# A change to a kernel

A Trainium2 kernel in raw Bass. Each change is traced through the code before it is run; then its result is given, and at the end why.

## The inputs

From the reference program:

~~~python
kernel_name = 'mk_gnn_ffn_d2_gnn_r16_70a71f'
~~~

The reference program's inputs, by name, type and shape:

~~~text
x: float32 [6250, 256]
src: int32 [100000]
dst: int32 [100000]
edge_attr_64: float32 [100000, 64]
L0_gnn_u: float32 [64, 128]
L0_gnn_W1: float32 [448, 512]
L0_gnn_b1: float32 [512]
L0_gnn_W2: float32 [512, 256]
L0_gnn_b2: float32 [256]
L0_ffn_Wr: float32 [256, 8]
L0_ffn_br: float32 [8]
L0_ffn_W1: float32 [8, 256, 512]
L0_ffn_b1: float32 [8, 512]
L0_ffn_W2: float32 [8, 512, 256]
L0_ffn_b2: float32 [8, 256]
L0_ffn_gamma: float32 [256]
L0_ffn_beta: float32 [256]
L1_gnn_W: float32 [256, 256]
L1_ffn_gate_w: float32 [256, 8]
L1_ffn_gate_b: float32 [8]
L1_ffn_w1: float32 [8, 256, 1024]
L1_ffn_b1: float32 [8, 1024]
L1_ffn_w2: float32 [8, 1024, 256]
L1_ffn_b2: float32 [8, 256]
~~~

## The kernel

This version passes the check below. Parts that the changes do not touch are left out, as marked.

~~~python
import concourse.bass as bass
from concourse import mybir
from contextlib import ExitStack
NODES, EDGES, D, DE, DG = 6250, 100000, 256, 64, 128
P = 125
T, ET = NODES // P, EDGES // P
GT = 2
G, N = T // GT, GT * P
EB = 10
B = ET // EB
K = 5
HID0, HID1, HID2 = 512, 512, 1024
E, CAP = 8, 977
SLOTS = 1000
ST = SLOTS // P
# ... lines 16 to 21 left out
TB = -(-NODES // BR)
# ... lines 23 to 28 left out
ND = 5
# ... lines 30 to 47 left out
NB = NODES + 128
# ... lines 49 to 66 left out
XW = D + 3
EPS = 1e-5
FMAX = 3.4028234663852886e38
class Steps:
    def __init__(self, sem=None):
        self.sem, self.base, self.k = sem, 0, 0
    def up(self):
        self.k += 1
        return 1
    def value(self):
        return self.base + self.k
def in_turns(eng, steps, body, total, head, tail, unit, first=0):
    per = 0
    for g in range(first, first + head):
        had = steps.value()
        body(g)
        per = steps.value() - had
    start = steps.value()
    with eng.Fori((first + head) // unit, (total - tail) // unit) as i:
        for s in range(unit):
            g = i * unit + s
            steps.base, steps.k = start + (g - first - head) * per, 0
            body(g, s)
            assert steps.k == per
    steps.base, steps.k = start + (total - tail - first - head) * per, 0
# ... lines 92 to 100 left out
def build(nc, a, out):
    f32, f32r, bf16, i32, u32 = mybir.dt.float32, mybir.dt.float32r, mybir.dt.bfloat16, mybir.dt.int32, mybir.dt.uint32
    ALU, ACT, AX = mybir.AluOpType, mybir.ActivationFunctionType, mybir.AxisListType.X
    ctx = ExitStack()
    with ctx:
        def sb(name, shape, dt=f32):
            return ctx.enter_context(nc.sbuf_tensor(name, shape, dt))
        def sem(name):
            return ctx.enter_context(nc.semaphore(name))
        place = {}
        def area(name, shape):
            place[name] = -(-nc.sbuf_base // 32) * 32
            return sb(name, shape)
        def dram(name, rows, cols):
            return nc.dram_tensor(name, (rows, cols), f32, kind="Internal").ap()
        sorted_rows = [dram(f"sorted{c}", CG[c] * GA * BR, RW) for c in range(len(CB))]
        node_sum = [dram(f"node_sum{k}", NODES + P, D) for k in range(K)]
        hid_x = nc.dram_tensor("hid_x", (G, 128, 4 * N), f32, kind="Internal").ap()
        h_rows = dram("h_rows", NODES, D)
        h_parts = dram("h_parts", TB * BR, 2 * D)
        ends_kept = dram("ends_kept", P, 3 * ET)
        tab_kept = dram("tab_kept", BR, 2 * ND * TB + ND)
        sorted_ends = nc.dram_tensor("sorted_ends", (BR, 2, KS), f32, kind="Internal").ap()
        x3_rows = dram("x3_rows", NODES, XW)
        x_area = area("x", [128, T * D])
        x = x_area[0:P, :].rearrange("p (t d) -> p t d", t=T)
        big = area("big", [128, T * D])
        mid = area("mid", [128, 10240])
        hT = area("hT", [128, 2, 8, N])
        xg_area = area("xg", [P, 2 * GT * D])
        xg = xg_area[:, :].rearrange("p (s t d) -> p s t d", s=2, t=GT)
# ... lines 132 to 138 stand in the diff
        KEPT = 3 * ET
# ... lines 140 to 147 stand in the diff
        ones = ones_all[0:P, :]
        iota_f = sb("lo_iota", [128, 2 * P])
        lo_iota = iota_f[0:P, :]
        hi_iota = sb("hi_iota", [P, T])
        e_iota = sb("e_iota", [P, E])
        n_iota = sb("n_iota", [P, T])
        spare = sb("spare", [P, 1])
        not_first = sb("not_first", [P, P])
        dup = sb("dup", [P, 2, EB])
        windows = sb("windows", [1, 2 * B])
        met = sb("met", [P, 1])
        in_order = sb("in_order", [1, 1], i32)
        away = sb("away", [P, 2, EB])
        iota_i = sb("iota_i", [128, 2 * P], i32)
        neg_half = sb("neg_half", [P, T])
        stat = sb("stat", [P, 2, GT, 6])
        mv = sb("mv", [P, 2, GT, 2])
        var = sb("var", [P, 2, GT])
        rstd = sb("rstd", [P, 2, GT])
        stat2 = sb("stat2", [P, 2, GT, 6])
        mv2 = sb("mv2", [P, 2, GT, 2])
        var2 = sb("var2", [P, 2, GT])
        rstd2 = sb("rstd2", [P, 2, GT])
        stat5 = sb("stat5", [P, 5, 6])
        mv5 = sb("mv5", [P, 5, 2])
        mv1 = sb("mv1", [P, T, 2])
        rstd1 = sb("rstd1", [P, T])
        cnt = sb("cnt", [P, T])
# ... lines 176 to 186 left out
        rt_id = sb("rt_id", [1, E], u32)
# ... lines 188 to 202 left out
        rowb, o = cut(big, P, 0, 2 * EB * P)
        S, o = cut(big, P, o, 2 * EB * P)
        SL, o = cut(big, P, o, EB * P)
        SL = SL.rearrange("p (t q) -> p t q", t=EB)
        rowb = rowb.bitcast(i32).rearrange("p (s t q) -> p s t q", s=2, t=EB)
        S = S.rearrange("p (s t q) -> p s t q", s=2, t=EB)
        bk_count = big[0:P, 0:EB * max(CB) * TB]
        pos = big[0:P, 12000:12000 + ET]
        bk_hot = mid[0:P, 0:EB * max(CB) * TB // 2].bitcast(bf16)
        src_i = xTg[0:P, :, :, :].rearrange("p a c n -> p (a c n)")[:, 0:ET].bitcast(i32)
        src_hi = big[0:P, 11000:11000 + EB * max(CB)]
# ... lines 214 to 222 left out
        quo_i = quo_i.bitcast(i32)
        place_words, o = cut(ends, 1, o, WP * NGA)
        place_words = place_words.bitcast(i32)
        step_off, o = cut(ends, TB, o, 2)
        dst_i = big[0:P, 9800:9800 + DB * EB].bitcast(i32)
        dst_p = big[0:P, 10200:10200 + DB * EB]
        btab = big[:, 11200:11200 + 2 * ND * TB + ND]
        first_words = big[0:1, 11700:11700 + ND * TB].bitcast(i32)
        assert o <= 2 * 8 * N
        va = [area_.rearrange("p (t d) -> p t d", t=EB) for area_ in (
            yb[:, :, :, :].rearrange("p s t d -> p (s t d)")[:, 0:EB * RW], wk_area[0:P, 0:EB * RW],
            xh[:, :, :, :].rearrange("p s t d -> p (s t d)")[:, 0:EB * RW], mid[0:P, 9386:9386 + EB * RW])]
        to_row = [idx_a[:, 0, :], idx_a[:, 1, :], idx_b[:, 0, :], idx_b[:, 1, :]]
        rows2, o = cut(big, BR, 0, NS * GA * RW)
        node_hot, _ = cut(big, BR, o, 2 * GA * BR)
        rows2 = rows2.rearrange("p (s t d) -> p s t d", s=NS, t=GA)
        node_hot = node_hot.rearrange("p (s t q) -> p s t q", s=2, t=GA)
        ohl, o = cut(big, P, o, CT * P)
        ohh, o = cut(big, P, o, CT * T)
# ... lines 242 to 245 left out
        hl_i = mid[0:P, 2 * ET:3 * ET].bitcast(i32)
        hl_w = mid[0:P, 3 * ET:4 * ET]
        raw_i = mid[0:100, 7200:9200].bitcast(i32).rearrange("t (k c p) -> t k c p", k=2, c=8)
# ... lines 249 to 263 left out
        xnT = big[:, 0:2 * NODES].rearrange("p (c n) -> p c n", c=2)
# ... lines 265 to 281 left out
        acc = big[0:P, 0:T * D].rearrange("p (t d) -> p t d", t=T)
        accT = big[:, 0:2 * NB].rearrange("p (c n) -> p c n", c=2)
# ... lines 284 to 300 left out
        at_words, o = cut(hT_flat, 1, o, NHB)
        at_words = at_words.bitcast(i32)
        range_words, o = cut(hT_flat, 1, o, len(RANGES) + 1)
        range_words = range_words.bitcast(i32)
        assert o <= 4000
        kept_lo = xTg[:, :, :, :].rearrange("p a c n -> p (a c n)")[:, 0:KS]
        idx4 = idx_a[:, :, :].rearrange("p s (j k) -> p (s j) k", j=2)
        tab_in = ends[:, 2800:2800 + 2 * ND * TB + ND]
        near = ps[:, 6, 0:500]
        tab = mid[0:P, 0:2 * K * GT * D].rearrange("p (s k t d) -> p s k t d", s=2, k=K, t=GT)
        row3 = xg_area[:, 16 * T:(16 + XW - D) * T].rearrange("p (t c) -> p t c", t=T)
        lo_hot, o = cut(big, P, 0, 2 * EB * P)
        hi_hot, o = cut(big, P, o, 2 * EB * E * ST)
        lo_hot = lo_hot.rearrange("p (s t q) -> p s t q", s=2, t=EB)
        hi_hot = hi_hot.rearrange("p (s t q) -> p s t q", s=2, t=EB)
        slot_token, slot_none, slot_from, slot_to = (wk_area[0:P, k * E * ST:(k + 1) * E * ST] for k in range(4))
        slot_from, slot_to = slot_from.bitcast(u32), slot_to.bitcast(u32)
        gate = big[0:P, 8240:8240 + 10 * T * E].rearrange("p (k q) -> p k q", k=10)
        gate3 = gate.rearrange("p k (t e) -> p k t e", t=T)
        g50 = xg[:, :, :, :].rearrange("p s t d -> p (s t d)")[:, 0:16 * T].rearrange("p (k t) -> p k t", k=16)
        prob = row3[:, :, PROB - D]
        acc_gate = wk_area[0:P, 0:2 * T * E].rearrange("p (t c e) -> p t c e", t=T, c=2)
        x_gate = yb[:, :, :, :].rearrange("p s t d -> p (s t d)")[:, 0:T * E]
        x_now = xh[:, 0, 0, :]
        xT1 = ends[:, KEPT:KEPT + 2 * P].rearrange("p (c n) -> p c n", c=2)
        id_gw = hT_flat[:, 3608:3608 + 2 * IW].rearrange("p (c n) -> p c n", c=2)
        tile_end, gate_sum = g50[:, 14, 0:E], g50[:, 15, 0:E]
        from_idx = idx_a[:, :, 0:ST]
# ... lines 329 to 335 stand in the diff
        xT_lo = over("xT_lo", "x", 4000, [128, 2, 2, N])
        h_whole = x_area[:, 5000:5000 + 8 * N].rearrange("p (m n) -> p m n", m=8)
        w1_hi = [over("w1_hi0", "x", 7000, [128, 2, HID2]), over("w1_hi1", "big", XE, [128, 2, HID2])]
        w2_hi = [over("w2_hi0", "x", 7000 + 2 * HID2, [128, 8, D]), over("w2_hi1", "big", XE + 2 * HID2, [128, 8, D])]
        w1_lo = over("w1_lo", "mid", 0, [128, 2, 2, HID2])
        w2_lo = over("w2_lo", "mid", 4096, [128, 2, 8, D])
        xT_hi = over("xT_hi", "xTg", 0, [128, 2, 2, N])
        nanw = mid[0:P, 8192:8192 + 4 * GT * D].rearrange("p (k t d) -> p k t d", k=4, t=GT)
        x_in = a["x"].rearrange("(t p) d -> p t d", p=P)
        out_v = out.rearrange("(t p) d -> p t d", p=P)
        attr = [a["edge_attr_64"][CFIRST[c] * EB * P:(CLAST[c] + 1) * EB * P, :].rearrange("(p i) d -> p i d", p=P) for c in range(len(CB))]
        src_in = [a["src"][CFIRST[c] * EB * P:(CLAST[c] + 1) * EB * P].rearrange("(p i) -> p i", p=P) for c in range(len(CB))]
        dst_in = [a["dst"][CFIRST[c] * EB * P:(CLAST[c] + 1) * EB * P].rearrange("(p i) -> p i", p=P) for c in range(ND)]
        sorted_v = [t.rearrange("(p t) d -> p t d", p=BR) for t in sorted_rows]
        sorted_z = [t.rearrange("(p t) d -> p (t d)", p=BR) for t in sorted_rows]
        h_v = h_rows.rearrange("(t p) d -> p t d", p=P)
        hp_v = h_parts[0:NODES, :].rearrange("(t p) d -> p t d", p=P)
        ns_v = [t[0:NODES, :].rearrange("(t p) d -> p t d", p=P) for t in node_sum]
        x3_v = x3_rows.rearrange("(t p) d -> p t d", p=P)
        s_dve, s_pool = sem("dve_steps"), sem("pool_steps")
        s_raw, s_x, s_wA, s_cst, s_wB, s_b2r = sem("raw_ends_in"), sem("x_in"), sem("wA_in"), sem("small_in"), sem("wB_in"), sem("b2rows_in")
        s_start, s_zreg = sem("zeros_then_floats_set"), [sem(f"region_zeroed{k}") for k in range(5)]
        s_src = [sem(f"src_in{k}") for k in range(2)]
        s_hist, s_histp, s_pos, s_words = sem("bucket_args"), sem("bucket_products"), sem("positions_set"), sem("place_words_set")
        s_col, s_put = sem("low_column_set"), [sem(f"edge_rows_put{k}") for k in range(NV)]
        s_csel, s_cmm = sem("count_onehots_set"), sem("counts_in_psum")
        s_srow, s_hot2, s_a2 = [sem(f"sorted_rows_in{i}") for i in range(NS)], sem("node_onehots_set"), sem("bucket_sums_in_psum")
        s_const = sem("constants_set")
# ... lines 364 to 393 left out
        s_xe, s_wE = [sem(f"slot_rows_in{i}") for i in range(2)], [sem(f"wE_in{i}") for i in range(2)]
# ... lines 395 to 412 left out
        QN = E * ST // GT
        QE = ST // GT
        HALF = (2, 3, 6, 7)
        HALF0 = (2, 3, 6, 1)
        def chunk_of(b):
            return max(c for c in range(len(CB)) if CFIRST[c] <= b)
        def of_expert(e, es, j):
            return (e, es, j) if j < QE else (e + 1, 1 - es, j - QE)
        def weight_piece(k, w1_, w2_):
            return w1_[:, k, :] if k < 2 else w2_[:, 4 * (k - 2):4 * (k - 1), :]
        block = ctx.enter_context(nc.Block())
        @block.sync
        def _(sp):
            steps = Steps()
            def load_ends(c):
                sp.dma_start(src_i[:, CFIRST[c] * EB:(CLAST[c] + 1) * EB], src_in[c]).then_inc(s_src[min(c, 1)], 16)
                if c < ND:
                    sp.dma_start(dst_i[:, CFIRST[c] * EB:(CLAST[c] + 1) * EB], dst_in[c]).then_inc(s_src[min(c, 1)], 16)
            def load_block(b):
                c, k = chunk_of(b), b % NV
                if b >= NV:
                    sp.wait_ge(s_put[k], 16 * EB * (b // NV))
                i = (b - CFIRST[c]) * EB
                sp.dma_start(va[k][:, :, 0:DE], attr[c][:, i:i + EB, :]).then_inc(s_va[k], 16)
            def zero_region(c, j):
                sp.dma_start(sorted_z[c][:, j * GA * RW:(j + 1) * GA * RW], z[:, 0:GA * RW]).then_inc(s_zreg[ZSEM[c]], 16)
            def load_hidden(g, s=None):
                s = g % 2 if s is None else s
                if not (isinstance(g, int) and g < 2):
# ... lines 442 to 447 stand in the diff
            sp.wait_ge(s_zreg[0], 16 * CG[0])
            for b in range(1, NV):
                load_block(b)
            for j in range(ZHALF):
                zero_region(1, j)
            sp.dma_start(raw_i[:, 0], a["src"].rearrange("(c t p) -> t c p", c=8, p=P)).then_inc(s_raw, 16)
            sp.dma_start(raw_i[:, 1], a["dst"].rearrange("(c t p) -> t c p", c=8, p=P)).then_inc(s_raw, 16)
            sp.dma_start(h_parts[NODES:TB * BR, :], z[0:TB * BR - NODES, 0:2 * D]).then_inc(s_kept, 16)
            regions = [(c, j) for c in range(2, len(CB)) for j in range(CG[c])]
            for b in range(NV, B):
                load_block(b)
                for _ in range(1 + b % 2):
                    if regions:
                        zero_region(*regions.pop(0))
                if b == WEIGHTS_AT:
                    sp.wait_ge(s_rawT, 1)
                    w1 = a["L0_gnn_W1"]
                    sp.dma_start(wA1x, w1[0:D, :].rearrange("(c p) f -> p c f", p=128)).then_inc(s_wA, 16)
                    sp.dma_start(wU, w1[D + DE:D + DE + DG, :]).then_inc(s_wA, 16)
                    sp.dma_start(wA1e, w1[D:D + DE, :]).then_inc(s_wA, 16)
                    sp.dma_start(wA2, a["L0_gnn_W2"].rearrange("(c p) d -> p c d", p=128)).then_inc(s_wA, 16)
            sp.wait_ge(s_hxw, 16 * G)
            load_hidden(0)
            load_hidden(1)
            sp.wait_ge(s_sched, 1)
            sp.dma_start(ends_kept, ends[0:P, 0:KEPT]).then_inc(s_kept, 16)
            sp.dma_start(tab_kept, btab).then_inc(s_kept, 16)
            sp.wait_ge(s_kset, ND * TB)
# ... lines 476 to 543 left out
                    sp.dma_start(x3_v[p, n, 0:D], x[p, n, :]).then_inc(s_rows[s], 16)
                    sp.dma_start(out_v[p, n, :], x[p, n, :]).then_inc(s_base, 16)
            def load_weights(e, s):
                sp.dma_start(w1E[:, s], a["L1_ffn_w1"][bass.ds(e, 1)].rearrange("a (c p) f -> p (a c) f", p=128)).then_inc(s_wE[s], 16)
                sp.dma_start(w2E[:, s], a["L1_ffn_w2"][bass.ds(e, 1)].rearrange("a (c p) d -> p (a c) d", p=128)).then_inc(s_wE[s], 16)
            def load_biases(e, s):
                with nc.allow_non_contiguous_dma(reason="a bias as a column"):
                    sp.dma_start(b1E[:, s], a["L1_ffn_b1"][bass.ds(e, 1)].rearrange("a (c p) -> p (a c)", p=128)).then_inc(s_wE[s], 16)
                sp.dma_start(b2E[:, s], a["L1_ffn_b2"][bass.ds(e, 1)].rearrange("a d -> (a d)").partition_broadcast(P)).then_inc(s_wE[s], 16)
            sp.wait_ge(s_upd, UPD + 1)
            for e in range(2):
                load_weights(e, e)
            in_turns(sp, steps, store_x3, G, 2, 3, 2)
            for e in range(2):
                load_biases(e, e)
            sp.wait_ge(s_gate, 2)
            with nc.allow_non_contiguous_dma(reason="three columns of the experts' rows"):
                for p in ROW_PARTS:
                    sp.dma_start(x3_v[p, :, D:XW], row3[p]).then_inc(s_prob, 16)
            def load_expert(e, s=None):
                s = e % 2 if s is None else s
                sp.wait_ge(s_y5, (e - 1) * QE)
                load_weights(e, s)
                load_biases(e, s)
            in_turns(sp, steps, load_expert, E, 0, 2, 2, first=2)
            for s in range(2):
                sp.wait_ge(s_sc[s], 16 * GT * QN // 2)
            sp.wait_ge(s_base, PW * G)
# ... lines 572 to 578 stand in the diff
            def low_column(b):
                c, k, n = chunk_of(b), b % NV, slice(b * EB, (b + 1) * EB)
                if b == CFIRST[c]:
                    act.wait_ge(s_pos, c + 1)
                if b >= NV:
                    act.wait_ge(s_put[k], 16 * EB * (b // NV))
                act.activation(va[k][:, :, CW:CW + 1], src_lo[:, n].unsqueeze(2), ACT.Copy)
                if b < DB:
                    act.activation(va[k][:, :, CW + 1:RW], dst_p[:, n].unsqueeze(2), ACT.Copy)
                act.activation(to_row[k], pos[:, n], ACT.Copy).then_inc(s_col, 1)
            for b in range(NV):
                low_column(b)
            for j in range(ZHALF, CG[1]):
                act.dma_start(sorted_z[1][:, j * GA * RW:(j + 1) * GA * RW], z[:, 0:GA * RW]).then_inc(s_zreg[ZSEM[1]], 16)
            def row(name):
                return a[name].partition_broadcast(P)
            with nc.allow_non_contiguous_dma(reason="biases and u[0] as columns"):
                act.dma_start(b1A[:, :], a["L0_gnn_b1"].rearrange("(c p) -> p c", p=128)).then_inc(s_cst, 16)
                act.dma_start(u0[:, :], a["L0_gnn_u"][0:1, :].rearrange("a p -> p a")).then_inc(s_cst, 16)
            act.dma_start(b2A[:, :], row("L0_gnn_b2")).then_inc(s_cst, 16)
            act.dma_start(wr[:, :, :], a["L0_ffn_Wr"].rearrange("(c p) e -> p c e", p=128)).then_inc(s_cst, 16)
            act.dma_start(rt[:, 0, :], a["L0_ffn_br"].rearrange("(a e) -> a e", a=1)).then_inc(s_cst, 16)
            act.dma_start(gamma[:, :], row("L0_ffn_gamma")).then_inc(s_cst, 16)
            act.dma_start(beta[:, :], row("L0_ffn_beta")).then_inc(s_cst, 16)
            act.dma_start(wG[:, :, :], a["L1_gnn_W"].rearrange("(c p) e -> p c e", p=128)).then_inc(s_cst, 16)
            act.dma_start(gw[:, :, :], a["L1_ffn_gate_w"].rearrange("(c p) e -> p c e", p=128)).then_inc(s_cst, 16)
            act.dma_start(gb[:, :], row("L1_ffn_gate_b")).then_inc(s_cst, 16)
            for b in range(NV, XH_AT):
# ... lines 607 to 733 left out
            def ln1_again(g, s):
                if not (isinstance(g, int) and g < 2):
                    act.wait_ge(s_yr, YR + g - 1)
                for t in range(GT):
                    n = bass.ds(g * GT + t, 1)
                    i_ = act.activation(yb[:, s, t, :], x[:, n, :].rearrange("p a d -> p (a d)"), ACT.Identity, bias=ln1_bias[:, n], scale=rstd1[:, n])
# ... lines 740 to 872 left out
                        i_ = act.activation(h_whole[:, m, :], ps[:, HALF[i], m % 2 * N:(m % 2 + 1) * N], ACT.Relu, bias=b1E[:, es, m:m + 1])
                    i_.then_inc(s_h5e, 1)
                    if i:
                        hi(i - 1)
                hi(3)
            def expert(e, es=None):
                last = isinstance(e, int) and e == E - 1
                es = e % 2 if es is None else es
                for j in range(QE):
                    q, s = e * QE + j, j % 2
                    if not (last and j == QE - 1):
                        hidden5(q + 1, 1 - s, of_expert(e, es, j + 1)[1])
                    if not (last and j >= QE - 2):
                        T5_hi(q + 2, s)
                    if 1 <= j <= 2 and not last:
                        act.wait_ge(s_wE[1 - es], uses(e + 1, 1 - es, 64))
                        for k in range(2 * j - 2, 2 * j):
                            split_weights(e + 1, 1 - es, k)
            act.wait_ge(s_base, PW * G)
            for i in range(2):
                act.wait_ge(s_rows[i], PW * ((G + 1 - i) // 2))
            act.wait_ge(s_wE[0], 64)
            for k in range(4):
                split_weights(0, 0, k)
            T5_hi(0, 0)
            T5_hi(1, 1)
            hidden5(0, 0, 0)
            in_turns(act, steps, expert, E, 2, 2, 2)
# ... lines 901 to 911 stand in the diff
            pool.wait_ge(s_pool, steps.value())
            nc.gpsimd.affine_select(out=ident[:, :], in_=ident[:, :], compare_op=ALU.not_equal, fill=1.0, base=0,
                                    pattern=[[-1, 128]], channel_multiplier=1).then_inc(s_pool, steps.up())
            nc.gpsimd.affine_select(out=before[:, :], in_=before[:, :], compare_op=ALU.is_ge, fill=1.0, base=0,
                                    pattern=[[-1, P]], channel_multiplier=1).then_inc(s_pool, steps.up())
            nc.gpsimd.affine_select(out=not_first[:, :], in_=not_first[:, :], compare_op=ALU.is_ge, fill=1.0, base=0,
                                    pattern=[[1, P]], channel_multiplier=-1).then_inc(s_pool, steps.up())
            nc.gpsimd.tensor_copy(iota_f[:, :], iota_i[:, :]).then_inc(s_pool, steps.up())
            nc.gpsimd.tensor_copy(hi_iota[:, :], iota_i[0:P, 0:T]).then_inc(s_pool, steps.up())
            nc.gpsimd.tensor_copy(e_iota[:, :], iota_i[0:P, 0:E]).then_inc(s_pool, steps.up())
            pool.wait_ge(s_pool, steps.value())
            nc.gpsimd.iota(iota_i[:, 0:T], [[P, T]], base=0, channel_multiplier=1).then_inc(s_pool, steps.up())
            pool.wait_ge(s_pool, steps.value())
            nc.gpsimd.tensor_copy(n_iota[:, :], iota_i[0:P, 0:T]).then_inc(s_pool, steps.up())
            nc.gpsimd.tensor_scalar(spare[:, :], iota_i[0:P, 0:1], float(NODES), None, ALU.add).then_inc(s_const, 1)
            def put_rows(b, k, c):
                pool.wait_ge(s_va[k], b * 4 + (16 - 4 * k))
                pool.wait_ge(s_col, b + 1)
                pool.nop(nofuse=True)
                for i in range(EB):
                    nc.gpsimd.indirect_dma_start(sorted_rows[c], bass.IndirectOffsetOnAxis(to_row[k][:, i:i + 1], 0), va[k][:, i, :], None).then_inc(s_put[k], 16)
            def put_blocks(c, first, last):
                with pool.Fori(first // NV, last // NV) as i:
                    for k in range(NV):
                        put_rows(i * NV + k, k, c)
            def root(ready, done, n, out_, in_):
                pool.wait_ge(ready, n)
                nc.gpsimd.tensor_tensor(out_, in_, neg_half[:, 0:in_.shape[1]], ALU.pow).then_inc(done, 1)
# ... lines 940 to 951 left out
            nc.gpsimd.tensor_tensor(dis[:, :], deg[:, :], neg_half[:, :], ALU.pow).then_inc(s_pool, steps.up())
            pool.wait_ge(s_pool, steps.value())
# ... lines 954 to 986 left out
            def gather_in_order(hb, s=None):
# ... lines 988 to 992 left out
                for i in range(HW):
                    nc.gpsimd.indirect_dma_start(mg4[:, s, i, :], None, h_rows, bass.IndirectOffsetOnAxis(idx4[:, s, i:i + 1], 0)).then_inc(s_gk[s], 16)
            def gather(b, s):
# ... lines 996 to 999 left out
                for i in range(EB):
                    nc.gpsimd.indirect_dma_start(mg[:, s, i, :], None, h_rows, bass.IndirectOffsetOnAxis(idx_a[:, s, i:i + 1], 0)).then_inc(s_gk[2 * s + i // HW], 16)
            def messages(b, s=None):
                s = b % 2 if s is None else s
                if not (isinstance(b, int) and b == B - 1):
                    gather(b + 1, 1 - s)
                pool.wait_ge(s_mcp, b + 1)
                for i in range(EB):
                    k = i % K
                    if not (isinstance(b, int) and b == 0 and i < K):
                        pool.wait_ge(s_mt[k], b * (16 * EB // K) + 16 * (i // K))
                    pool.nop(nofuse=True)
                    nc.gpsimd.indirect_dma_start(node_sum[k], bass.IndirectOffsetOnAxis(idx_b[:, s, i:i + 1], 0),
                                                 ms[:, s, i, :], None, compute_op=ALU.add).then_inc(s_mt[k], 16)
            with pool.If_eq(pool.to_reg(pool.value_load(in_order[0:1, 0:1], min_val=0, max_val=1)), 1):
                in_turns(pool, steps, gather_in_order, NHB, 4, 4, 4)
            with pool.Else():
                pool.wait_ge(s_fzd, 16 * 8 * K)
                gather(0, 0)
                in_turns(pool, steps, messages, B, 2, 2, 2)
            root(s_v3, s_r3, 1, row3[:, :, 1:2].rearrange("p t a -> p (t a)"), rstd1[:, :])
            def hidden_lo(q, s):
                if not (isinstance(q, int) and q < 2):
                    pool.wait_ge(s_o5, q - 1)
                for i in range(4):
                    m = slice(2 * i, 2 * i + 2)
                    pool.wait_ge(s_hhi, q * 4 + (i + 1))
                    nc.gpsimd.tensor_tensor(h_lo[:, s, m, :], h_whole[:, m, :], h_hi[:, s, m, :].bitcast(f32), ALU.subtract).then_inc(s_hlo, 1)
            def scatter_results(q, es, j):
# ... lines 1029 to 1039 stand in the diff
                for j in range(QE):
                    q, s = e * QE + j, j % 2
                    if not (fixed and e == E - 1 and j == QE - 1):
                        hidden_lo(q + 1, 1 - s)
                    if not (fixed and e == E - 1):
                        if j == 0:
                            pool.wait_ge(s_from, e + 2)
                        pool.wait_ge(s_xn, q + 3)
                        pool.nop(nofuse=True)
                        gather_rows(1 - es, j)
                    if not (fixed and q == 0):
                        scatter_results(q - 1, es if j else 1 - es, j - 1 if j else QE - 1)
            for i in range(2):
                pool.wait_ge(s_rows[i], PW * ((G + 1 - i) // 2))
            pool.wait_ge(s_prob, PW)
            pool.wait_ge(s_from, 1)
            pool.nop(nofuse=True)
            for j in range(QE):
                if j >= 2:
                    pool.wait_ge(s_xe[j % 2], 16 * GT)
                    pool.nop(nofuse=True)
                gather_rows(0, j)
            pool.wait_ge(s_base, PW * G)
            hidden_lo(0, 0)
            in_turns(pool, steps, expert, E, 2, 2, 2)
            scatter_results(QN - 1, (E - 1) % 2, QE - 1)
        @block.vector
        def _(dve):
            v = nc.vector
            st = Steps(s_dve)
            unsorted = Steps(s_dvf)
            def settle(c=st):
                dve.wait_ge(c.sem, c.value())
# ... lines 1073 to 1078 stand in the diff
            def high_low(hi_, lo_, whole, quo_i_, quo_w_):
                v.tensor_scalar(quo_i_, whole, 1.0 / P, None, ALU.mult).then_inc(s_dve, st.up())
                settle()
                v.tensor_copy(hi_, quo_i_).then_inc(s_dve, st.up())
                settle()
                v.scalar_tensor_tensor(lo_, hi_, -float(P), whole, ALU.mult, ALU.add).then_inc(s_dve, st.up())
                settle()
                for sign, op, bound in ((-1.0, ALU.is_lt, 0.0), (1.0, ALU.is_ge, float(P))):
                    v.tensor_scalar(quo_w_, lo_, bound, sign, op, ALU.mult).then_inc(s_dve, st.up())
                    settle()
                    v.tensor_tensor(hi_, hi_, quo_w_, ALU.add).then_inc(s_dve, st.up())
                    v.scalar_tensor_tensor(lo_, quo_w_, -float(P), lo_, ALU.mult, ALU.add).then_inc(s_dve, st.up())
                    settle()
            def positions(c):
                n, nt = EB * CB[c], GA * CG[c]
                cols = slice(CFIRST[c] * EB, (CLAST[c] + 1) * EB)
                hot = bk_hot[:, 0:TB * n].rearrange("p (h i) -> p h i", h=TB)
                count = bk_count[:, 0:TB * n].rearrange("p (h i) -> p h i", h=TB)
                total, full, rest, tiles, rows, starts = (bk_one[:, i:i + 1] for i in range(6))
                part, tile_ = quo_i[:, 0:n], quo_w[:, 0:n]
                dve.wait_ge(s_src[min(c, 1)], 16 * (len(CB) + ND - 2) if c else 32)
                if c < ND:
                    v.tensor_scalar(dst_p[:, cols], dst_i[:, cols], 1.0, None, ALU.add).then_inc(s_dve, st.up())
                v.tensor_scalar(part, src_i[:, cols], 7, None, ALU.logical_shift_right).then_inc(s_dve, st.up())
                v.tensor_scalar(tile_.bitcast(i32), src_i[:, cols], BR - 1, None, ALU.bitwise_and).then_inc(s_dve, st.up())
                settle()
                v.tensor_copy(src_hi[:, 0:n], part).then_inc(s_dve, st.up())
                v.tensor_copy(src_lo[:, cols], tile_.bitcast(i32)).then_inc(s_dve, st.up())
# ... lines 1107 to 1134 left out
                base = ps[0:P, 5, 64:64 + TB]
                v.scalar_tensor_tensor(base, ps[0:P, 5, 0:TB], -1.0 - FAR, bk_ends[:, 0:TB], ALU.add, ALU.subtract).then_inc(s_dve, st.up())
# ... lines 1137 to 1139 left out
                v.tensor_tensor(count, count, base.unsqueeze(2).to_broadcast([P, TB, n]), ALU.add).then_inc(s_dve, st.up())
# ... lines 1141 to 1196 left out
            v.tensor_copy(raw_f, raw_i).then_inc(s_start, 1)
# ... lines 1198 to 1284 left out
            def by_turns(body, total, c, first_turn=0):
                body(total[0], 0, total[0] // 2 + 1)
                had = c.value()
                body(total[0] + 1, 1, total[0] // 2 + 1)
                per, start = c.value() - had, c.value()
                with dve.Fori(total[0] // 2 + 1, total[1] // 2) as i:
                    for s in range(2):
                        c.base, c.k = start + (i * 2 + s - 2 - total[0]) * per, 0
                        body(i * 2 + s, s, i + 1)
                        assert c.k == per
                c.base, c.k = start + (total[1] - total[0] - 2) * per, 0
# ... lines 1296 to 1321 left out
            def mlp(g, s=None):
# ... lines 1323 to 1330 left out
                v.tensor_tensor(yb[:, s], ps[0:P, 4 + s, :].rearrange("p (t d) -> p t d", t=GT),
                                b2A[:, :].unsqueeze(1).to_broadcast([P, GT, D]), ALU.add).then_inc(s_o0e, 1)
                dve.wait_ge(s_o0e, g + 1)
                v.tensor_tensor(xs, xs, yb[:, s], ALU.add).then_inc(s_dve, st.up())
# ... lines 1335 to 1347 left out
            v.tensor_scalar(mean[:, :], mean[:, :], 1.0 / NODES, None, ALU.mult).then_inc(s_router, 1)
# ... lines 1349 to 1363 left out
            v.tensor_scalar(rt[:, 6, :], rt[:, 3, :], float(NODES), None, ALU.mult).then_inc(s_dve, st.up())
# ... lines 1365 to 1400 left out
            def ffn0(g, s=None):
# ... lines 1402 to 1404 left out
                y, z = yb[:, s], wk[:, 0]
# ... lines 1406 to 1437 left out
            def add_window(hb, s):
                word = dve.value_load(at_words[0:1, bass.ds(hb, 1)], min_val=0, max_val=NODES)
                word = nc.s_assert_within(word, 0, NODES, skip_runtime_bounds_check_because="a window starts at a node")
# ... lines 1441 to 1473 left out
            sorted_.base = TABS
            def in_order_sums():
# ... lines 1476 to 1481 left out
                for r, (w, chunks, off) in enumerate(RANGES):
                    base = tab_in[:, 2 * ND * TB + chunks[0]:2 * ND * TB + chunks[0] + 1]
                    v.tensor_scalar(range_words[0:1, r:r + 1], base[0:1, :], float(off), None, ALU.add).then_inc(s_tabs, sorted_.up())
                    v.tensor_scalar(less_base[:, r:r + 1], base, -1.0, -(FARM + off + 1.0), ALU.mult, ALU.add).then_inc(s_tabs, sorted_.up())
# ... lines 1486 to 1533 left out
            def msg_select(b, s, turn):
# ... lines 1535 to 1541 left out
                v.tensor_copy(idx_a[:, s, :], src_f[:, bass.ds(b * EB, EB)]).then_inc(c.sem, c.up())
                v.tensor_tensor(S[:, s], rowb[:, s], col.unsqueeze(2).to_broadcast([P, EB, P]), ALU.is_equal).then_inc(c.sem, c.up())
                settle(c)
                rows_to_add(s, col, idx_b[:, s, :], s_dsel, c)
            def sum_tables(g, s, turn):
                c = unsorted
                dve.wait_ge(s_drow[s], turn * (16 * K) + 16 * (B // 2))
                for k in range(1, K):
                    o_ = acc[:, bass.ds(g * GT, GT), :] if k == K - 1 else yb[:, s]
                    v.tensor_tensor(o_, tab[:, s, 0] if k == 1 else yb[:, s], tab[:, s, k], ALU.add).then_inc(
# ... lines 1552 to 1556 left out
            v.memset(big[:, 0:2 * NB], 0.0).then_inc(s_dve, st.up())
# ... lines 1558 to 1631 left out
            tt(gate3[:, 9], g50[:, 5, :].unsqueeze(2).to_broadcast([P, T, ST]), tile_end.unsqueeze(1).to_broadcast([P, T, ST]), ALU.is_ge)
            red(g50[:, 7, :], gate3[:, 9], ALU.add)
            v.scalar_tensor_tensor(g50[:, 8, :], g50[:, 7, :], -float(P), g50[:, 5, :], ALU.mult, ALU.add).then_inc(s_dve, st.up())
            v.scalar_tensor_tensor(g50[:, 9, :], g50[:, 4, :], float(ST), g50[:, 7, :], ALU.mult, ALU.add).then_inc(s_dve, st.up())
# ... lines 1636 to 1640 left out
            for c in range(T // EB):
# ... lines 1642 to 1645 left out
                v.tensor_tensor(hi_, lo_iota[:, 1:1 + E * ST].unsqueeze(1).to_broadcast([P, EB, E * ST]),
                                g50[:, 11, n].unsqueeze(2).to_broadcast([P, EB, E * ST]), ALU.is_equal).then_inc(s_dve, st.up())
# ... lines 1648 to 1650 left out
                v.tensor_tensor(hi_, hi_, g50[:, 12, n].unsqueeze(2).to_broadcast([P, EB, E * ST]), ALU.mult).then_inc(s_hot, 1)
            dve.wait_ge(s_grk, T // EB + 1)
            v.tensor_copy(slot_token, ps[0:P, 4, 0:E * ST]).then_inc(s_dve, st.up())
            settle()
            ts(slot_none, slot_token, 0.0, float(NODES + 1), ALU.is_equal, ALU.mult)
            v.scalar_tensor_tensor(slot_to, slot_token, -1.0, slot_none, ALU.add, ALU.add).then_inc(s_dve, st.up())
            ts(slot_from, slot_token, -1.0, 0.0, ALU.add, ALU.max)
            v.tensor_copy(from_idx[:, 0, :], slot_from[:, 0:ST]).then_inc(s_from, 1)
# ... lines 1659 to 1666 left out
            def slot_rows(q, s, es, j):
                if not (isinstance(q, int) and q < 2):
                    dve.wait_ge(s_t5, q - 1)
                for t in range(GT):
                    row = xe[:, es, GT * j + t, :]
                    i_ = v.tensor_scalar(xh[:, s, t, :], row[:, 0:D], row[:, MEAN:MEAN + 1], row[:, RSTD:RSTD + 1], ALU.subtract, ALU.mult)
                i_.then_inc(s_xn, 1)
            def expert_out(e, es=None):
                fixed = isinstance(e, int)
                es = e % 2 if es is None else es
                for j in range(QE):
                    s = j % 2
                    q = e * QE + j
                    y, r = yb[:, s], nanw
                    last = fixed and e == E - 1
                    if j == 0:
                        v.tensor_copy(out_idx[:, es, :], slot_to[:, bass.ds(e * ST, ST)]).then_inc(s_dve, st.up())
                        settle()
                        if not last:
                            v.tensor_copy(from_idx[:, 1 - es, :], slot_from[:, bass.ds((e + 1) * ST, ST)]).then_inc(s_from, 1)
# ... lines 1687 to 1691 left out
                    if not (last and j >= QE - 3):
                        _, es3, j3 = of_expert(e, es, j + 3)
                        dve.wait_ge(s_xe[1 - s], uses(q + 3, 1 - s, 16 * GT))
# ... lines 1695 to 1699 left out
                    for t in range(GT):
                        i_ = v.tensor_scalar(r[:, 1, t, :], r[:, 0, t, :], xe[:, es, GT * j + t, PROB:PROB + 1], None, ALU.mult)
# ... lines 1702 to 1712 left out
                    v.copy_predicated(y, r[:, 3].bitcast(u32), r[:, 1]).then_inc(s_dve, st.up())
                    settle()
                    v.tensor_tensor(y, y, xe[:, es, GT * j:GT * (j + 1), 0:D], ALU.add).then_inc(s_y5, 1)
                    dve.wait_ge(s_y5, q + 1)
            for k in range(4):
                split_weights(0, 0, k)
            dve.wait_ge(s_xe[0], 16 * GT)
            slot_rows(0, 0, 0, 0)
            dve.wait_ge(s_xe[1], 16 * GT)
            slot_rows(1, 1, 0, 1)
            T5_lo(0, 0)
            T5_lo(1, 1)
            dve.wait_ge(s_xe[0], 2 * 16 * GT)
            slot_rows(2, 0, 0, 2)
            in_turns(dve, st, expert_out, E, 2, 2, 2)
        @block.tensor
        def _(pe):
            steps = Steps()
            mm, tr = nc.tensor.matmul, nc.tensor.transpose
            def bucket_products(c):
                pe.wait_ge(s_hist, 3 * c + 1)
                mm(ps[0:TB, 4, 0:1], bk_cnt, ones[:, 0:1], start=True, stop=True).then_inc(s_histp, 1)
                pe.wait_ge(s_hist, 3 * c + 2)
                mm(ps[0:P, 5, 0:TB], bk_one[:, 4:5].to_broadcast([TB, P]), before[0:TB, 0:TB], start=True, stop=False)
                mm(ps[0:P, 5, 0:TB], before[:, :], bk_cnt, start=False, stop=True)
                mm(ps[0:TB, 4, 8:9], before[0:TB, 0:TB], bk_one[:, 3:4], start=True, stop=True).then_inc(s_histp, 1)
                pe.wait_ge(s_hist, 3 * c + 3)
                if c < ND:
                    mm(ps[:, 4, 64:64 + TB], bk_one[:, 3:4].to_broadcast([TB, BR]), ident[0:TB, 0:TB], start=True, stop=True)
                    mm(ps[:, 4, 128:128 + TB], bk_one[:, 5:6].to_broadcast([TB, BR]), ident[0:TB, 0:TB], start=True, stop=True)
                mm(ps[0:1, 6, 0:GA * CG[c]], step_off[:, 0:1], bk_ge[:, 0:GA * CG[c]], start=True, stop=True).then_inc(s_histp, 1)
# ... lines 1744 to 1750 stand in the diff
            i_.then_inc(s_rawT, 1)
            pe.wait_ge(s_sch, 1)
            mm(ps[:, 3, 0:2 * B], ones[0:1, 0:1].to_broadcast([1, 128]), windows[:, :], start=True, stop=True).then_inc(s_schp, 1)
            pe.wait_ge(s_sch, 2)
            mm(ps[0:1, 4, 16:17], met[:, :], ones[:, 0:1], start=True, stop=True).then_inc(s_schp, 1)
            pe.wait_ge(s_wA, 64)
            pe.wait_ge(s_cst, 160)
            for m in range(4):
                i_ = mm(ps[:, 5, m:m + 1], wU[:, m * 128:(m + 1) * 128], u0[:, :], start=True, stop=True)
            i_.then_inc(s_bA, 1)
            def T0(g, s):
                pe.wait_ge(s_x0, g + 1)
                if not (isinstance(g, int) and g < 2):
                    pe.wait_ge(s_t0e, g - 1)
                for t in range(GT):
                    for c in range(2):
                        i_ = tr(ps[:, s, c * N + t * P:c * N + (t + 1) * P], xg[:, s, t, c * 128:(c + 1) * 128], ident[0:P, 0:P])
                i_.then_inc(s_t0, 1)
            def hidden_x(g, s):
                pe.wait_ge(s_t0e, g + 1)
                for m in range(4):
                    if isinstance(g, int) and g == 0 and m < 2:
                        pe.wait_ge(s_bAset, 1)
                    else:
                        pe.wait_ge(s_hx, g * 4 + (m - 1))
                    for c in range(2):
                        i_ = mm(ps[:, 5 + m % 2, 0:N], wA1x[:, c, m * 128:(m + 1) * 128], xTg[:, s, c, :], start=(c == 0), stop=(c == 1))
                    i_.then_inc(s_h0, 1)
# ... lines 1779 to 2044 left out
            for c in range(T // EB):
                pe.wait_ge(s_hot, c + 1)
                for i in range(EB):
                    i_ = mm(ps[0:P, 4, 0:E * ST], lo_hot[:, c % 2, i, :], hi_hot[:, c % 2, i, :],
# ... lines 2049 to 2105 left out
def kernel(**inputs):
# ... lines 2107 to 2116 left out
    out = nc.dram_tensor("out_0", (NODES, D), mb.dt.float32, kind="ExternalOutput").ap()
    build(nc, aps, out)
    return run(nc, [arrays], core_ids=[0]).results[0]["out_0"]
~~~

## The check

Each version is built for the chip and then run in the instruction-level simulator with its race detector on. The run must end, and the outputs must be finite and agree with the reference within bounds. A version can fail by a data race, a semaphore race, a deadlock, NaN or inf, wrong values, a read of memory that it has not written, or a refusal by the build. The simulator fills memory that was never written with NaN and refuses most reads of bytes that still belong to an earlier tile.

## Change 1, to the kernel above

~~~diff
--- before.py
+++ after.py
@@ -132,7 +132,8 @@
         inv = sb("inv", [BR, TB])
         xh = sb("xh", [P, 2, GT, D])
         xTg = area("xTg", [128, 2, 2, N])
-        yb = sb("yb", [P, 2, GT, D])
+        yb_all = sb("yb", [128, 2, GT, D])
+        yb = yb_all[0:P, :, :, :]
         wk_area = sb("wk", [P, 2 * GT * D])
         wk = wk_area[:, :].rearrange("p (s t d) -> p s t d", s=2, t=GT)
         ends = area("ends", [128, 2 * 8 * N])
@@ -140,8 +141,9 @@
         src_f, dst_f = ends[0:P, 0:ET], ends[0:P, ET:2 * ET]
         not_dst = ends[0:P, 2 * ET:KEPT]
         aT = ends[0:DE, KEPT:KEPT + 2 * N].rearrange("p (s n) -> p s n", s=2)
-        idx_a = sb("idx_a", [P, 2, EB], u32)
-        idx_b = sb("idx_b", [P, 2, EB], u32)
+        from_all = sb("idx_a", [128, 2, EB], u32)
+        to_all = sb("idx_b", [128, 2, EB], u32)
+        idx_a, idx_b = from_all[0:P, :, :], to_all[0:P, :, :]
         ident = sb("ident", [128, 128])
         before = sb("before", [P, P])
         ones_all = sb("ones", [128, P])
@@ -329,7 +331,8 @@
         out_idx = idx_b[:, :, 0:ST]
         XE = -(-2 * ST * XW // 8) * 8
         assert XE + 2 * HID2 + 8 * D <= 8240
-        xe = big[0:P, 0:2 * ST * XW].rearrange("p (s t d) -> p s t d", s=2, t=ST)
+        xe_all = big[:, 0:2 * ST * XW].rearrange("p (s t d) -> p s t d", s=2, t=ST)
+        xe = xe_all[0:P, :, :, :]
         w1E = mid[:, 0:2 * 2 * HID2].rearrange("p (s c f) -> p s c f", s=2, c=2)
         w2E = mid[:, 4096:4096 + 2 * 8 * D].rearrange("p (s c d) -> p s c d", s=2, c=8)
         h_lo = over("h_lo", "x", 0, [128, 2, 8, N])
@@ -442,6 +445,7 @@
                     sp.wait_ge(s_h1e, g * 2 - 2)
                 sp.dma_start(hx[:, s], hid_x[bass.ds(g, 1)].rearrange("a p (m n) -> p (a m) n", m=4)).then_inc(s_hxin[s], 16)
             load_ends(0)
+            sp.wait_ge(s_start, 2)
             load_block(0)
             for c in range(1, len(CB)):
                 load_ends(c)
@@ -572,7 +576,7 @@
         @block.scalar
         def _(act):
             steps = Steps()
-            act.wait_ge(s_start, 1)
+            act.wait_ge(s_start, 2)
             act.wait_ge(s_va[0], 16)
             for j in range(CG[0]):
                 act.dma_start(sorted_z[0][:, j * GA * RW:(j + 1) * GA * RW], z[:, 0:GA * RW]).then_inc(s_zreg[ZSEM[0]], 16)
@@ -901,11 +905,15 @@
         @block.gpsimd
         def _(pool):
             steps = Steps()
+            nc.gpsimd.iota(from_all[:, :, :].rearrange("p s j -> p (s j)").bitcast(i32), [[0, 2 * EB]], base=0, channel_multiplier=0).then_inc(s_pool, steps.up())
+            nc.gpsimd.iota(to_all[:, :, :].rearrange("p s j -> p (s j)").bitcast(i32), [[0, 2 * EB]], base=NODES, channel_multiplier=0).then_inc(s_pool, steps.up())
+            pool.wait_ge(s_pool, steps.value())
             nc.gpsimd.memset(ident[:, :], 0.0).then_inc(s_pool, steps.up())
             nc.gpsimd.memset(not_first[:, :], 0.0).then_inc(s_pool, steps.up())
             nc.gpsimd.memset(before[:, :], 0.0).then_inc(s_pool, steps.up())
             nc.gpsimd.memset(ones_all[:, :], 1.0).then_inc(s_pool, steps.up())
             nc.gpsimd.memset(neg_half[:, :], -0.5).then_inc(s_pool, steps.up())
+            pool.wait_ge(s_start, 2)
             for k in range(NV):
                 nc.gpsimd.memset(va[k][:, :, DE:CW], 1.0).then_inc(s_pool, steps.up())
             nc.gpsimd.iota(iota_i[:, :], [[1, 2 * P]], base=0, channel_multiplier=0).then_inc(s_pool, steps.up())
@@ -1029,11 +1037,11 @@
                 pool.wait_ge(s_y5, q + 1)
                 pool.nop(nofuse=True)
                 for t in range(GT):
-                    nc.gpsimd.indirect_dma_start(out, bass.IndirectOffsetOnAxis(out_idx[:, es, GT * j + t:GT * j + t + 1], 0), yb[:, j % 2, t, :],
+                    nc.gpsimd.indirect_dma_start(out, bass.IndirectOffsetOnAxis(to_all[:, es, GT * j + t:GT * j + t + 1], 0), yb_all[:, j % 2, t, :],
                                                  None, bounds_check=NODES - 1, oob_is_err=False).then_inc(s_sc[j % 2], 16)
             def gather_rows(es, j):
                 for t in range(GT * j, GT * (j + 1)):
-                    nc.gpsimd.indirect_dma_start(xe[:, es, t, :], None, x3_rows, bass.IndirectOffsetOnAxis(from_idx[:, es, t:t + 1], 0)).then_inc(s_xe[j % 2], 16)
+                    nc.gpsimd.indirect_dma_start(xe_all[:, es, t, :], None, x3_rows, bass.IndirectOffsetOnAxis(from_all[:, es, t:t + 1], 0)).then_inc(s_xe[j % 2], 16)
             def expert(e, es=None):
                 fixed = isinstance(e, int)
                 es = e % 2 if es is None else es
@@ -1073,6 +1081,7 @@
             def settle_fixed():
                 settle()
                 dve.nop(nofuse=True)
+            v.memset(yb_all[96:128, :, :, :], 0.0).then_inc(s_start, 1)
             v.memset(z, 0.0).then_inc(s_start, 1)
             v.memset(bk_ends[:, 0:1], 0.0).then_inc(s_dve, st.up())
             v.memset(bk_ge[:, 2 * P:], 1.0).then_inc(s_dve, st.up())
@@ -1744,7 +1753,7 @@
             pe.wait_ge(s_const, 1)
             for c in range(len(CB)):
                 bucket_products(c)
-            pe.wait_ge(s_start, 2)
+            pe.wait_ge(s_start, 3)
             for k in range(2):
                 for c in range(8):
                     i_ = tr(ps[0:P, 2 * k + c // 4, (c % 4) * 100:(c % 4 + 1) * 100], raw_f[:, k, c, :], ident[0:100, 0:100])
~~~

### Trace

1. The hunks in order.
- Tiles: `yb` becomes `yb_all` `[128, 2, GT, D]` with `yb = yb_all[0:P]`.
- Indices: `idx_a` and `idx_b` become `from_all` and `to_all` `[128, 2, EB]`, with `0:P` views under the old names.
- `xe_all = big[:, 0:2*ST*XW]`, with `xe` its `0:P` view.
- SP: wait `s_start >= 2` between `load_ends(0)` and `load_block(0)`.
- ACT: the first wait on `s_start` goes from 1 to 2.
- Pool: two iotas and a wait on `s_pool` at the head, and a wait `s_start >= 2` before the `va[k]` memsets.
- Pool: scatter and gather use all 128 rows of index and data.
- DVE: a memset of `yb_all[96:128]` increments `s_start`, ahead of the one on `z`.
- PE: the wait on `s_start` before the transposes goes from 2 to 3.

2. Shapes and space. P = 125, so each widened tile gains partitions 125 to 127. Bytes per partition are unchanged: `yb` 2*2*256*4 = 4096, each index tile 2*10*4 = 80. An allocation with fewer partitions already reserves its bytes on all 128, so no address moves. `yb[:, :, :, :].rearrange("p s t d -> p (s t d)")` on the `0:P` view is still contiguous inside a partition, and forms such as `yb[:, s]` are also applied to views such as `S[:, s]`. `idx_a[:, :, :].rearrange(...)` for `idx4` keeps its shape.

3. Does the `yb_all[96:128]` memset hit live data? It covers rows 96 to 124 too, which belong to `va[0]`, carved from `yb`. Three first users of `va[0]` exist.
- SP: `load_block(0)` writes `va[0][:, :, 0:DE]`, and now follows `sp.wait_ge(s_start, 2)`. `load_ends(0)` before it writes `src_i` in `xTg` and `dst_i` in `big`, neither in `yb`.
- Pool: `memset(va[k][:, :, DE:CW], 1.0)` follows `pool.wait_ge(s_start, 2)`.
- ACT: `low_column(0)` writes column CW, after `act.wait_ge(s_start, 2)`.
All three are ordered behind the memset. The start partition 96 with 32 rows stays within one quadrant and inside the tile.

4. Values of `s_start`. DVE increments it at the yb memset (1), the z memset (2) and `tensor_copy(raw_f, raw_i)` (3). The Trainium skill describes the VectorE queue as strict FIFO, and each increment sits on its producing instruction, so the value 2 covers both memsets. ACT reads `z` in its zeroing DMAs and needs 2: it has 2. PE reads `raw_f` and needs 3: it has 3. SP reads `z` only after `sp.wait_ge(s_zreg[0], 16 * CG[0])`, which completes ACT's DMAs that came after the value 2. No different increment can stand in for the one meant. Whether a left-out line also waits on `s_start` cannot be seen.

5. Can the new waits close a cycle? The two memsets are the first instructions of the vector block and wait on nothing. SP, ACT and Pool therefore pass. Pool then reaches `s_const`, PE starts `bucket_products(0)`, and DVE's `positions(0)` gets `s_src[0]` at 32 from `load_ends(0)`, issued before SP's new wait. The third increment needs `raw_i`, loaded by SP after its wait for 2, not for 3. No cycle.

6. The two iotas. `from_all` is viewed as `[128, 20]` i32 with pattern `[[0, 20]]`, base 0 and channel multiplier 0: all zeros. `to_all` gets 6250 everywhere. 2*EB = 20 matches the flattened width, and the output is in SBUF, legal for GpSimd. Both use `steps.up()`, so later `steps.value()` waits grow by 2 together. The wait printed on `spare`'s path remains relative.

7. Does an iota race with ACT's `to_row[k]` writes into rows 0 to 124 of those tiles? The iotas are waited for by `pool.wait_ge(s_pool, steps.value())`, long before `spare` raises `s_const`. PE waits `s_const` before `bucket_products`. DVE's position computation reads the products in PSUM bank 5 (`ps[0:P, 5, 0:TB]`), and ACT waits `s_pos`. DVE's wait on `s_histp` is in left-out lines; the printed use of those products puts the iotas before ACT's activation.

8. Do rows 125 to 127 of the indices keep their values? Printed later writers are ACT into `to_row`, `tensor_copy(idx_a[:, s, :], ...)`, `rows_to_add(s, col, idx_b[:, s, :], ...)`, `from_idx[...]` and `out_idx[...]`. All go through the `0:P` views, so the tails stay 0 and 6250.

9. Gather. `xe_all[:, es, t, :]` is `[128, 259]`, with offsets `from_all[:, es, t:t+1]` `[128, 1]`; `from_idx` is the column slice 0:8 of the same tile, so rows 0 to 124 use the same indices. Tail rows read row 0 of `x3_rows`, which has 6250 rows. Row 0 is written by then: Pool has waited on `s_rows` for both parities and on `s_prob`, which cover columns 0:D and D:XW.

10. Do the tail destinations clobber anything in `big`? Columns used are 2*8*259 = 4144, and XE = -(-4144 // 8) * 8 = 4144. `w1_hi1` starts at 4144 and `w2_hi1` ends at 4144 + 2048 + 2048 = 8240, so no byte is shared with the weights on rows 125 to 127. `lo_hot` and `hi_hot` are cut with P rows. The 128-row views `xnT` and `accT` do cover these columns. Could PE still be reading `accT`? That serves the graph layer that yields `x`; the first gather waits for the stores of `x3_rows` made from `x`, and for `s_from`, set after the routing and `s_grk`. The lines that read `accT` are left out, but its consumers precede `x` being stored. The suspicion closes on `pool.wait_ge(s_rows[i], PW * ((G + 1 - i) // 2))`.

11. Repeated gathers on the tails. Slot (es, t) is refilled two experts later. Expert 0 fills slot 0, expert 1 slot 1; at e = 1, j = 0 Pool waits `s_from >= 3` and `s_xn >= q + 3` before refilling slot 0. DVE's `s_from` increment in `expert_out(1)` comes after it consumed slot 0's rows, behind its waits on `s_xe`. So the older DMA has completed, tail rows included. At the last expert `not (fixed and e == E - 1)` stops the gathers. The counts stay 16 per DMA.

12. Scatter. Source `yb_all[:, j % 2, t, :]`: tail rows were written with 0.0 by DVE and Pool saw `s_start >= 2`, so there is no unwritten read. Later printed writers of `yb` use 0:P, disjoint from the tails. The tail indices are 6250 > `bounds_check=NODES - 1` = 6249 with `oob_is_err=False`, so those rows are dropped. Empty slots already take this path: token 0 gives -1 + 6251 = 6250. The skill warns that repeated destination indices in one scatter lose writes; the tails name no row that lands, so no real row is duplicated. Rows 0 to 124 carry the same data and indices.

13. Weighing. The riskiest new accesses are the memset over rows 96 to 124 of `va[0]`, closed by the three waits for `s_start >= 2`, and the gather into rows 125 to 127 of `big`, closed by the `s_rows` and `s_from` waits with XE = 4144. Initialisation, bounds and semaphore counts agree. What remains is a left-out wait on `s_start` or a left-out use of the renamed tiles. The forecast is that the version passes.

Verdict before the run: it passes the check (chance of passing: 88 in 100).

### Result

The version passed the check. It also gave the right result on a Trainium2 chip.

## Why change 1 passed

A near version failed with a data race:

~~~text
RaceCondition: Single-core race (core 0)
WRITE(yb) without proper synchronization with prior op WRITE(yb) which is Pool instruction #8, but this WRITE is only synchronized with Pool instructions through #4. The current op is SDMA packets on HWDGE queue of SP (qSPDynamicHW) engines 0,1,2,3,4 (#2 on engine 0).
Prior Instruction I-7911 :  PL Memset out=[dt.float32@yb_set:[[1024, 128], [1, 1024]]] mode=Const constant=0  update:S[pool_steps]++1
[cut]
~~~

From that version to this one:

~~~diff
--- before.py
+++ after.py
@@ -446,4 +446,5 @@
                 sp.dma_start(hx[:, s], hid_x[bass.ds(g, 1)].rearrange("a p (m n) -> p (a m) n", m=4)).then_inc(s_hxin[s], 16)
             load_ends(0)
+            sp.wait_ge(s_start, 2)
             load_block(0)
             for c in range(1, len(CB)):
@@ -576,5 +577,5 @@
         def _(act):
             steps = Steps()
-            act.wait_ge(s_start, 1)
+            act.wait_ge(s_start, 2)
             act.wait_ge(s_va[0], 16)
             for j in range(CG[0]):
@@ -907,5 +908,4 @@
             nc.gpsimd.iota(from_all[:, :, :].rearrange("p s j -> p (s j)").bitcast(i32), [[0, 2 * EB]], base=0, channel_multiplier=0).then_inc(s_pool, steps.up())
             nc.gpsimd.iota(to_all[:, :, :].rearrange("p s j -> p (s j)").bitcast(i32), [[0, 2 * EB]], base=NODES, channel_multiplier=0).then_inc(s_pool, steps.up())
-            nc.gpsimd.memset(yb_all[:, :, :, :], 0.0).then_inc(s_pool, steps.up())
             pool.wait_ge(s_pool, steps.value())
             nc.gpsimd.memset(ident[:, :], 0.0).then_inc(s_pool, steps.up())
@@ -914,4 +914,5 @@
             nc.gpsimd.memset(ones_all[:, :], 1.0).then_inc(s_pool, steps.up())
             nc.gpsimd.memset(neg_half[:, :], -0.5).then_inc(s_pool, steps.up())
+            pool.wait_ge(s_start, 2)
             for k in range(NV):
                 nc.gpsimd.memset(va[k][:, :, DE:CW], 1.0).then_inc(s_pool, steps.up())
@@ -1081,4 +1082,5 @@
                 settle()
                 dve.nop(nofuse=True)
+            v.memset(yb_all[96:128, :, :, :], 0.0).then_inc(s_start, 1)
             v.memset(z, 0.0).then_inc(s_start, 1)
             v.memset(bk_ends[:, 0:1], 0.0).then_inc(s_dve, st.up())
@@ -1752,5 +1754,5 @@
             for c in range(len(CB)):
                 bucket_products(c)
-            pe.wait_ge(s_start, 2)
+            pe.wait_ge(s_start, 3)
             for k in range(2):
                 for c in range(8):
~~~

The easiest place to break is the overlay of `va[0]` on `yb`. Clearing `yb_all[96:128]` also covers partitions 96 to 124, and the first edge block lands there at kernel start.

The near version cleared all of `yb_all` with a Pool memset. SP issued `load_block(0)` with no wait on that memset. The message names a write of `yb` from SP's HWDGE queue against the prior Pool Memset of 128 partitions by 1024 elements. It says the DMA was synchronized with Pool only through #4, while the memset is #8. The DMA is likely `load_block(0)`, since `load_ends(0)` writes `xTg` and `big`.

In the passing version the clear is DVE's and increments `s_start`, the `z` memset makes it 2, and `sp.wait_ge(s_start, 2)` stands before `load_block(0)`. `pool.wait_ge(s_start, 2)` orders Pool's ones columns and `act.wait_ge(s_start, 2)` orders ACT's writes. The ACT raise also keeps `z` covered, because the value 1 now proves only the `yb` clear. PE's target moves to 3 so it still means that `raw_f` is written.

The deciding rule, from the message, is that two writes to the same bytes on different queues need a semaphore between them. The chip run also gave the right result.

The trace in hindsight. The forecast was right. Step 3 decided it: it named all three first writers of `va[0]` and the waits for 2, and step 4 recounted the shifted `s_start` values. Step 7 rested partly on DVE's left-out wait for `s_histp`, step 10 on left-out readers of `accT`, and step 4 left open an unseen wait on `s_start`. The pass shows no fault from these in this build, though not which unseen lines do the ordering.

To carry over. When an added clear covers a tile that other views overlay, list each engine's and DMA queue's first write through those views and check that it waits for the clear. If the clear increments an existing semaphore, recount every target on it.
